# Attention-value epilogue reworked from one unit at a time to pairs, with the PSUM output bank split into four 128-column rooms

A Trainium2 kernel in raw Bass, reviewed for correctness before it was run.

## The reference

~~~python
import numpy as np
import jax
import jax.numpy as jnp
def _softmax(x, axis=-1):
    return jax.nn.softmax(x, axis=axis)
def _gelu(x):
    return jax.nn.gelu(x, approximate=True)
def _silu(x):
    return jax.nn.silu(x)
def _sigmoid(x):
    return jax.nn.sigmoid(x)
def _layernorm(x, axis=-1, eps=1e-05):
    m = jnp.mean(x, axis=axis, keepdims=True)
    v = jnp.var(x, axis=axis, keepdims=True)
    return (x - m) / jnp.sqrt(v + eps)
def _scatter_add(tgt, idx, src, axis=0):
    return tgt.at[idx].add(src)
def _segment_sum(src, seg, n):
    return jax.ops.segment_sum(src, seg, n)
kernel_name = 'mk_prb_d1_jaxref_r8_5cb91b'
def setup_inputs(seed: int=0):
    np.random.seed(seed)
    _w = jnp.asarray
    def _L0_attn_setup():
        import jax, jax.numpy as jnp
        import numpy as np
        NUM_HEADS = 16
        key = jax.random.key(seed)
        ks = jax.random.split(key, 11)
        B, S, D = (4, 128, 128)
        M = 128
        hd = D // NUM_HEADS
        s = 0.02
        return {'x': jax.random.normal(ks[0], (B, S, D), jnp.float32), 'Wq': jax.random.normal(ks[1], (D, D), jnp.float32) * s, 'bq': jax.random.normal(ks[2], (D,), jnp.float32) * s, 'Wk': jax.random.normal(ks[3], (D, D), jnp.float32) * s, 'bk': jax.random.normal(ks[4], (D,), jnp.float32) * s, 'Wv': jax.random.normal(ks[5], (D, D), jnp.float32) * s, 'bv': jax.random.normal(ks[6], (D,), jnp.float32) * s, 'Wo': jax.random.normal(ks[7], (D, D), jnp.float32) * s, 'bo': jax.random.normal(ks[8], (D,), jnp.float32) * s, 'rel_k': jax.random.normal(ks[9], (2 * M + 1, hd), jnp.float32), 'rel_v': jax.random.normal(ks[10], (2 * M + 1, hd), jnp.float32)}
    _L0_attn_in = _L0_attn_setup()
    def _L0_ffn_setup():
        import jax, jax.numpy as jnp
        import numpy as np
        EPS = 1e-05
        def _quantize(W):
            gamma = jnp.mean(jnp.abs(W))
            return jnp.clip(jnp.round(W / (gamma + EPS)), -1.0, 1.0)
        key = jax.random.key(seed)
        k_x, k_w1, k_b1, k_w2, k_b2 = jax.random.split(key, 5)
        n_embd = 128
        d_ff = 4 * n_embd
        B, S = (4, 512)
        bound1 = 1.0 / np.sqrt(n_embd)
        bound2 = 1.0 / np.sqrt(d_ff)
        x = jax.random.normal(k_x, (B, S, n_embd), dtype=jnp.float32)
        W1 = jax.random.uniform(k_w1, (d_ff, n_embd), jnp.float32, -bound1, bound1)
        b1 = jax.random.uniform(k_b1, (d_ff,), jnp.float32, -bound1, bound1)
        W2 = jax.random.uniform(k_w2, (n_embd, d_ff), jnp.float32, -bound2, bound2)
        b2 = jax.random.uniform(k_b2, (n_embd,), jnp.float32, -bound2, bound2)
        return {'x': x, 'W1': W1, 'b1': b1, 'W2': W2, 'b2': b2}
    _L0_ffn_in = _L0_ffn_setup()
    _d = {'L0_attn_x': _L0_attn_in['x'], 'L0_attn_Wq': _L0_attn_in['Wq'], 'L0_attn_bq': _L0_attn_in['bq'], 'L0_attn_Wk': _L0_attn_in['Wk'], 'L0_attn_bk': _L0_attn_in['bk'], 'L0_attn_Wv': _L0_attn_in['Wv'], 'L0_attn_bv': _L0_attn_in['bv'], 'L0_attn_Wo': _L0_attn_in['Wo'], 'L0_attn_bo': _L0_attn_in['bo'], 'L0_attn_rel_k': _L0_attn_in['rel_k'], 'L0_attn_rel_v': _L0_attn_in['rel_v'], 'L0_ffn_W1': _L0_ffn_in['W1'], 'L0_ffn_b1': _L0_ffn_in['b1'], 'L0_ffn_W2': _L0_ffn_in['W2'], 'L0_ffn_b2': _L0_ffn_in['b2']}
    _x0 = _d['L0_attn_x']
    _d['L0_attn_x'] = jax.random.normal(jax.random.fold_in(jax.random.key(seed), 1), (16, 256, 128), dtype=_x0.dtype)
    del _x0
    return _d
def reference(L0_attn_x, L0_attn_Wq, L0_attn_bq, L0_attn_Wk, L0_attn_bk, L0_attn_Wv, L0_attn_bv, L0_attn_Wo, L0_attn_bo, L0_attn_rel_k, L0_attn_rel_v, L0_ffn_W1, L0_ffn_b1, L0_ffn_W2, L0_ffn_b2):
    def _L0_attn_ref(x, Wq, bq, Wk, bk, Wv, bv, Wo, bo, rel_k, rel_v):
        import jax, jax.numpy as jnp
        import numpy as np
        NUM_HEADS = 16
        B, S, D = x.shape
        H = NUM_HEADS
        hd = D // H
        M = (rel_k.shape[0] - 1) // 2
        def proj(W, b):
            return (x @ W.T + b).reshape(B, S, H, hd).transpose(0, 2, 1, 3)
        q = proj(Wq, bq)
        k = proj(Wk, bk)
        v = proj(Wv, bv)
        r = jnp.arange(S)
        idx = jnp.clip(r[None, :] - r[:, None], -M, M) + M
        rpk = rel_k[idx]
        rpv = rel_v[idx]
        content = jnp.einsum('bhqd,bhkd->bhqk', q, k)
        relative = jnp.einsum('bhqd,qkd->bhqk', q, rpk)
        scores = (content + relative) / jnp.sqrt(jnp.float32(hd))
        w = jax.nn.softmax(scores, axis=-1)
        out = jnp.einsum('bhqk,bhkd->bhqd', w, v) + jnp.einsum('bhqk,qkd->bhqd', w, rpv)
        out = out.transpose(0, 2, 1, 3).reshape(B, S, D)
        return out @ Wo.T + bo
    def _L0_ffn_ref(x, W1, b1, W2, b2):
        import jax, jax.numpy as jnp
        import numpy as np
        EPS = 1e-05
        def _quantize(W):
            gamma = jnp.mean(jnp.abs(W))
            return jnp.clip(jnp.round(W / (gamma + EPS)), -1.0, 1.0)
        Wq1 = _quantize(W1)
        Wq2 = _quantize(W2)
        h = jax.nn.relu(jnp.einsum('bsd,fd->bsf', x, Wq1) + b1)
        out = jnp.einsum('bsf,df->bsd', h, Wq2) + b2
        return out
    x = L0_attn_x
    xn = _layernorm(x, axis=-1)
    x = x + _L0_attn_ref(xn, L0_attn_Wq, L0_attn_bq, L0_attn_Wk, L0_attn_bk, L0_attn_Wv, L0_attn_bv, L0_attn_Wo, L0_attn_bo, L0_attn_rel_k, L0_attn_rel_v) + _L0_ffn_ref(xn, L0_ffn_W1, L0_ffn_b1, L0_ffn_W2, L0_ffn_b2)
    return x
_drawn_inputs = setup_inputs
def setup_inputs(seed=0):
    import zlib
    import numpy as np
    out = dict(_drawn_inputs(seed))
    spreads = {}
    factors = {'L0_attn_Wq': 8.0,
     'L0_attn_bq': 8.0,
     'L0_attn_Wk': 8.0,
     'L0_attn_bk': 200.0,
     'L0_attn_Wv': 21.439,
     'L0_attn_bv': 198.814,
     'L0_attn_Wo': 8.0,
     'L0_attn_bo': 200.0,
     'L0_attn_rel_k': 8.0,
     'L0_attn_rel_v': 8.0,
     'L0_ffn_b1': 8.0,
     'L0_ffn_b2': 200.0}
    for name, (base, spread) in spreads.items():
        noise = np.random.default_rng([zlib.crc32(name.encode()), seed]).standard_normal(out[name].shape)
        drawn = base * np.exp(spread * noise) if base else spread * noise
        out[name] = jnp.asarray(drawn.astype(out[name].dtype))
    for name, factor in factors.items():
        out[name] = (out[name] * factor).astype(out[name].dtype)
    return out
~~~

## The kernel before

This version passed the check below.

Parts that the change does not touch are left out, as marked.

~~~python
import math
from contextlib import ExitStack
import numpy as np
import concourse.bass as bass
from concourse import mybir
F32 = mybir.dt.float32
F16 = mybir.dt.float16
BF16 = mybir.dt.bfloat16
U32 = mybir.dt.uint32
ALU = mybir.AluOpType
ACT = mybir.ActivationFunctionType
X_AXIS = mybir.AxisListType.X
B, S, D = 16, 256, 128
H = 16
HD = D // H
M = 128
NREL = 2 * M + 1
FF = 4 * D
P = 128
TOK = B * S
KH = S // P
FT = FF // P
G, HH = 4, 4
PARTS = 3
KR = PARTS * 32
QN = 32
NQB = S // QN
J, Q0 = 4, 8
BG = B // 8
UNITS = B
COLS = H * QN
CH = 4
NCH = TOK // (CH * P)
VD = HH * HD
VC = 2 * VD
RC = PARTS * HD
QH = QN // 2
LO = COLS // 2
REL_PARTS = (4,) * 8
EW = 2 * S - J
ESTART = EW - S
PAD = S - 1 - M
NU = 2 * S - P
LN_EPS = 1e-5
Q_EPS = 1e-5
SCALE = 1.0 / math.sqrt(HD)
# ... lines 47 to 50 left out
def layer_kernel(nc, x, wqT, bq, wkT, bk, wvT, bv, woT, bo, rel_kT, rel_v, w1T, b1, w2T, b2, out):
    ctx = ExitStack()
    with ctx:
        def sb(name, shape, dt):
            return ctx.enter_context(nc.sbuf_tensor(name, shape, dt))
        def sem(name):
            return ctx.enter_context(nc.semaphore(name))
        q_dram = nc.dram_tensor("q_dram", (2, D, TOK), F16, kind="Internal").ap()
        qr_dram = nc.dram_tensor("qr_dram", (2, D, TOK), F16, kind="Internal").ap()
        relv_dram = nc.dram_tensor("relv_dram", (2 * S, HD), F32, kind="Internal").ap()
        y_dram = nc.dram_tensor("y_dram", (P, TOK // P, D), F32, kind="Internal").ap()
        rel_dram = nc.dram_tensor("rel_dram", (BG * NQB, G, 2, 4, 32, P), F32, kind="Internal").ap()
# ... lines 63 to 141 left out
        ps_s = ctx.enter_context(nc.psum_tensor("ps_s", [P, 2, KH, COLS], F32))
        ps_t = ctx.enter_context(nc.psum_tensor("ps_t", [P, 512], F32))
        ps_o = ctx.enter_context(nc.psum_tensor("ps_o", [P, 512], F32))
        ps_r = ctx.enter_context(nc.psum_tensor("ps_r", [P, 512], F32))
        ps_y = ctx.enter_context(nc.psum_tensor("ps_y", [P, 512], F32))
# ... lines 147 to 156 left out
def load_rel_queries(eng, v, qb, bg):
    for s in range(PARTS):
        src = query_source(v["qr_dram"], s, bg)
        for k in range(4):
            rows = slice(32 * s + HD * k, 32 * s + HD * k + HD)
            own = src.rearrange("h d n c -> d h n c")[:, :, bass.ds(qb, 1), 64 * k:64 * k + 64][:, :, 0, :]
            eng.dma_start(v["qrel"][rows, :, k, :], own).then_inc(v["qrel_in"], 16)
def load_queries(eng, v, qb, bg):
    for s in range(PARTS):
        src = query_source(v["q_dram"], s, bg)
        for k in range(4):
            rows = slice(32 * s + HD * k, 32 * s + HD * k + HD)
            own = src.rearrange("(g k) d n c -> k d g n c", k=HH)[k, :, :, bass.ds(qb, 1), :][:, :, 0, :]
            eng.dma_start(v["qbd"][rows, bg, :, k, :], own).then_inc(v["q_in"][bg], 16)
def stack_keys(eng, v, i, signal):
    cols = bass.ds(i * (2 * CH * P), 2 * CH * P)
# ... lines 173 to 175 left out
def save_rest(eng, v, i, signal):
    own = bass.ds(i * (2 * CH), 2 * CH)
    eng.dma_start(v["y_dram"][:, own, :], v["x_sb"][:, own, :]).then_inc(signal, 16)
def save_natural(eng, v, i):
    bg, part = i // BG, i % BG
# ... lines 181 to 187 left out
def down_part(nc, v, bank, fs, hid_used):
    for f in fs:
# ... lines 190 to 194 left out
        if hid_used is not None:
            ins.then_inc(hid_used, 1)
def add_bias(nc, v, bank, which):
    return nc.tensor.matmul(bank.rearrange("p (t n) -> p t n", t=CH), v["pick"][0:64, :],
# ... lines 199 to 207 left out
def build_first(nc, v):
# ... lines 209 to 222 left out
    E_CHUNK, GV_CHUNKS, BY_Q_CHUNK = 2, (3, 4, 5), 6
    GROUPS = ((0,), (1,), (2, 3), (4, 5), (6, 7))
    ctx = ExitStack()
    with ctx:
        def sem(name):
            return ctx.enter_context(nc.semaphore(name))
# ... lines 229 to 255 left out
        def _(sp):
# ... lines 257 to 266 left out
            for t, src in ((bvb, "bv"), (bobb, "bo"), (bo2b, "b2")):
                sp.dma_start(t, v[src].rearrange("(o d) -> o d", o=1).to_broadcast([P, D])).then_inc(row_in, 16)
            sp.dma_start(x_sb[:, 2 * CH:half, :], x_t[:, 2 * CH:half, :]).then_inc(x_in[2], 16)
            sp.dma_start(x_sb[:, half:, :], x_t[:, half:, :]).then_inc(x_in[3], 16)
            sp.dma_start(relv_dram[0:PAD, :], v["rel_v"][0:1, :].to_broadcast([PAD, HD])).then_inc(relv_out, 16)
            sp.dma_start(relv_dram[PAD:PAD + NREL, :], v["rel_v"][:, :]).then_inc(relv_out, 16)
            sp.dma_start(relv_dram[PAD + NREL:2 * S, :],
                         v["rel_v"][NREL - 1:NREL, :].to_broadcast([2 * S - PAD - NREL, HD])).then_inc(relv_out, 16)
            sp.wait_ge(relv_out, 48)
            win = bass.AP(tensor=relv_dram.tensor, offset=0, ap=[[HD, P], [1, NU * HD]])
# ... lines 277 to 313 left out
        def _(act):
# ... lines 315 to 321 left out
            def copy_xT(c):
                act.wait_ge(xnT_ready, c + 1)
                wait(act, v_ready, c - 1)
                nc.scalar.activation(xT[:, c % 2, :], ps_t[:, :], ACT.Copy).then_inc(xT_ready, 1)
                nc.scalar.activation(xT16[:, c % 2, 0, :], ps_t[:, :], ACT.Copy).then_inc(xhi_ready, 1)
            def hidden(c, f):
                act.wait_ge(h_ready, c * FT + f + 1)
                wait(act, hlo_ready[1 - f // 2], FT // 2 * (c + f // 2 - 1) + f % 2 + 1)
                nc.scalar.activation(hf[:, f % 2, :], ps_s[:, 0, f % 2, :], ACT.Relu, bias=bcol[:, 2 + f:3 + f])
                wait(act, hid_used, (c - 1) * FT + f + 1)
                nc.scalar.activation(hid[:, 0, f, :], ps_s[:, 0, f % 2, :], ACT.Relu,
                                     bias=bcol[:, 2 + f:3 + f]).then_inc(hhi_ready, 1)
# ... lines 334 to 344 left out
            def normalize(c):
                act.wait_ge(rstd_ready, group_of(c) + 1)
                wait(act, xnT_ready, c - 1)
                for t in range(CH):
                    last = nc.scalar.activation(xn[:, c % 2, t, :], x_sb[:, c * CH + t, :], ACT.Identity,
# ... lines 350 to 381 left out
        @block.gpsimd
        def _(pool):
            nc.gpsimd.memset(identf[:, :], 0.0).then_inc(zero_ready, 1)
            nc.gpsimd.memset(onesf, 1.0).then_inc(ones_ready, 1)
            nc.gpsimd.memset(neghalf[:, :], -0.5).then_inc(ones_ready, 1)
            pool.wait_ge(zero_ready, 1)
            nc.gpsimd.affine_select(out=identf[:, :], in_=identf[:, :], compare_op=ALU.not_equal, fill=1.0, base=0,
                                    pattern=[[-1, P]], channel_multiplier=1).then_inc(ident_ready, 1)
            pool.wait_ge(ones_ready, 2)
            def inverse_deviation(g):
                members = GROUPS[g]
                pool.wait_ge(var_ready, g + 1)
                own = slice(members[0] % 2, members[0] % 2 + len(members))
                nc.gpsimd.tensor_tensor(rstd[:, own, :].rearrange("p a t -> p (a t)"),
                                        vare[:, own, :].rearrange("p a t -> p (a t)"),
                                        neghalf[:, 0:CH * len(members)], ALU.pow).then_inc(power_ready, 1)
                pool.wait_ge(power_ready, g + 1)
                nc.gpsimd.tensor_tensor(shift[:, own, :].rearrange("p a t -> p (a t)"),
                                        mv[:, own, :, :].rearrange("p a t n -> p (a t) n")[:, :, 0],
                                        rstd[:, own, :].rearrange("p a t -> p (a t)"), ALU.mult).then_inc(rstd_ready, 1)
            def residues(part, s, c):
                pool.wait_ge((nat_hi_ready, nat_lo_ready)[s], c + 1)
                own = part.rearrange("p (n j x q y) -> p n j x q y", n=NQB, j=J, x=B // 2, y=2)[:, :, :, c, :, :]
                for b in range(2):
# ... lines 406 to 408 left out
            def hidden_low(c, f):
                pool.wait_ge(hhi_ready, c * FT + f + 1)
                nc.gpsimd.tensor_tensor(hid[:, 1, f, :], hf[:, f % 2, :], hid[:, 0, f, :], ALU.subtract).then_inc(hlo_ready[0], 1)
            nc.gpsimd.memset(v["qbd"][:, :, :, :, :].rearrange("p s g h c -> p (s g h c)").bitcast(F32), 0.0).then_inc(zero_q, 1)
# ... lines 413 to 415 left out
            for c in range(NCH):
# ... lines 417 to 425 left out
                if c == E_CHUNK:
                    pool.wait_ge(qlo_ready, c + 1)
                    pool.wait_ge(e_hi_ready, 1)
                    nc.gpsimd.tensor_tensor(e4[32:64, :], eraw[32:64, :], e4[32:64, :], ALU.subtract).then_inc(v["e_ready"], 1)
                    pool.wait_ge(v["e_ready"], 1)
                if c in GV_CHUNKS:
                    j = GV_CHUNKS.index(c)
                    pool.wait_ge(gv_hi_ready, j + 1)
                    nc.gpsimd.tensor_tensor(gv[:, third(j), 2 * HD:RC], gvraw[:, third(j), :], gv[:, third(j), 0:HD], ALU.subtract)
                if c == BY_Q_CHUNK:
                    pool.wait_ge(v["qrel_in"], 16 * PARTS * 4)
                    pool.wait_ge(nat_out[0], 32)
                    for part in range(2):
                        half_pair(nc, v, 0, part)
        @block.vector
        def _(dve):
            done = [0]
            def step(ins):
                done[0] = done[0] + 1
                ins.then_inc(dve_step, 1)
                dve.wait_ge(dve_step, done[0])
            def sums(c):
# ... lines 448 to 465 left out
            def query_low(c):
                dve.wait_ge(nat_hi_ready, c + 1)
                for b in range(2):
                    hi, lo = (q_nat[c // 2][:, s, :, 2 * (c % 2) + b, :] for s in range(2))
                    ins = nc.vector.scalar_tensor_tensor(
                        out=lo, in0=ps_o[:, S * b:S * b + S].rearrange("p (n q) -> p n q", q=QN),
                        scalar=bcol[:, 0:1], in1=hi, op0=ALU.add, op1=ALU.subtract)
                ins.then_inc(nat_lo_ready, 1)
            def add_hidden(c):
                dve.wait_ge(f_ready, c + 1)
# ... lines 476 to 540 left out
            for c in range(NCH):
# ... lines 542 to 554 left out
                if c == 0:
                    ternary(1, w2_ready)
                    dve.wait_ge(pad_in, 32)
                    mid = PAD + M
                    nc.vector.tensor_copy(eraw[:, 0:mid], rcol[:, 0:1].to_broadcast([KR, mid])).then_inc(pads_ready, 1)
                    nc.vector.tensor_copy(eraw[:, mid:], rcol[:, 1:2].to_broadcast([KR, EW - mid])).then_inc(pads_ready, 1)
        @block.tensor
        def _(pe):
            def transpose(c):
                pe.wait_ge(xn_ready, c + 1)
                wait(pe, xlo_ready, c)
                for t in range(CH):
                    ins = nc.tensor.transpose(ps_t[:, P * t:P * t + P], xn[:, c % 2, t, :], identf[:, :])
                ins.then_inc(xnT_ready, 1)
            def up(c, f):
                wait(pe, hhi_ready, c * FT + f - 1)
                for x in range(2):
                    ins = nc.tensor.matmul(ps_s[:, 0, f % 2, :], w16[:, 0, P * f:P * f + P], xT16[:, c % 2, x, :],
                                           start=(x == 0), stop=(x == 1))
                ins.then_inc(h_ready, 1)
            def down(c, f):
                if f == 0:
                    wait(pe, y_ready, c)
                pe.wait_ge(hlo_ready[f // 2], FT // 2 * c + f % 2 + 1)
                down_part(nc, v, ps_f, (f,), hid_used)
            pe.wait_ge(ones_ready, 2)
            pe.wait_ge(wabs_ready, 1)
            nc.tensor.matmul(ps_f[:, 0:2], onesf, wabs[:, :], start=True, stop=True).then_inc(gamma_ready, 1)
            pe.wait_ge(ident_ready, 1)
            transpose(0)
            pe.wait_ge(w_in, 48)
            for c in range(NCH):
                pe.wait_ge(xT_ready, c + 1)
                wait(pe, nat_lo_ready, c)
                nc.tensor.matmul(ps_o[:, :], wqkv[:, 0, :], xT[:, c % 2, :], start=True, stop=True).then_inc(q_ready, 1)
                if c == 0:
                    pe.wait_ge(w1_ready, 1)
# ... lines 592 to 605 left out
                up(c, 3)
                wait(pe, klo_ready, c)
                nc.tensor.matmul(ps_r[:, :], wqkv[:, 1, :], xT[:, c % 2, :], start=True, stop=True).then_inc(k_ready, 1)
                if c < NCH - 1:
                    transpose(c + 1)
                wait(pe, v_copied, 2 * c)
                if c == 0:
                    pe.wait_ge(wv_ready, 1)
# ... lines 614 to 618 left out
def build_main(nc, v):
# ... lines 620 to 627 left out
    PIECE = 8 * QN // 4
    NDMA = PARTS * 4
    LOADS = G
    HALVES = (((2, 1), (3, 0)), ((3, 1),), (), (), ((0, 0),), ((0, 1),), ((1, 0), (1, 1)), ((2, 0),))
    y_dram, out, ps_t = v["y_dram"], v["out"], v["ps_t"]
    OUT_PARTS = [(bg, qh) for qh in range(KH) for bg in range(BG)]
    NT = TOK // P
# ... lines 635 to 638 left out
    ALL = NQB * UNITS
    ctx = ExitStack()
    with ctx:
        def sem(name):
            return ctx.enter_context(nc.semaphore(name))
# ... lines 644 to 681 left out
            for g in groups:
                src = rel_dram[m, g, half].rearrange("j (y d) (h n) -> (d h) j y n", d=HD, h=HH)
                eng.dma_start(land[32 * g:32 * g + 32, m % 2, 4 * half:4 * half + 4, :, :], src).then_inc(last_in[half], 16)
        def block_of_att(m):
            qb, bg = m // BG, m % BG
            return attT[:, 8 * bg:8 * bg + 8, QN * qb:QN * qb + QN].rearrange("p b (x s) -> p x b s", x=8)
        def landed(m, part):
            return land[:, m % 2, :, part, :].rearrange("p x (s b) -> p x b s", b=8)
        def reciprocals(m):
            return rrden[:, m % 2, :].rearrange("p (x s b) -> p x b s", x=8, b=8)
        def unit(qb, k):
            if k < 0 and isinstance(qb, int) and qb == 0:
                return None
            return (qb - 1, k + UNITS) if k < 0 else (qb, k)
        @block.gpsimd
        def _(pool):
            def low_part(qb, k):
                pool.wait_ge(hi_ready, UNITS * qb + k + 1)
                nc.gpsimd.tensor_tensor(probs[:, k // 8, 1, 1, k % 8, :], p32[:, k % 2, 1, :],
                                        probs[:, k // 8, 0, 1, k % 8, :], ALU.subtract).then_inc(lo1_ready, 1)
            def add_high(m):
                pool.wait_ge(out_summed, 8 * (m + 1))
                pool.wait_ge(land_in[m % 2], 16 * LOADS * (m // 2 + 1))
                nc.gpsimd.tensor_tensor(block_of_att(m), block_of_att(m), landed(m, 0), ALU.add).then_inc(att_hi_added, 1)
            def add_low(m):
                pool.wait_ge(att_hi_added, m + 1)
                nc.gpsimd.tensor_tensor(block_of_att(m), block_of_att(m), landed(m, 2), ALU.add).then_inc(att_lo_added, 1)
            def normalize(m):
                pool.wait_ge(att_lo_added, m + 1)
                pool.wait_ge(rrden_ready, 4 * (m + 1))
                nc.gpsimd.tensor_tensor(block_of_att(m), block_of_att(m),
                                        reciprocals(m), ALU.mult).then_inc(att_ready, 1)
            def body(qb, last):
                for k in range(UNITS):
                    n = UNITS * qb + k
                    su = qb * BG + k // 8 + (k % 8 >= 4)
                    for x, half in HALVES[k % 8] if 0 < su < NQB * BG else ():
                        pool.wait_ge(qrel_in, (su + 1) * (16 * NDMA))
                        pool.wait_ge(scores_ready, 8 * (su - 1) + 2 * x + 2)
                        pool.wait_ge(maxT_ready, n + 1)
                        half_pair(nc, v, x, half)
                    if unit(qb, k - 1):
                        if n + 1 < ALL:
                            pool.wait_ge(half_copied, n + 2)
                            pool.wait_ge(scores_ready, n + 2)
                        low_part(*unit(qb, k - 1))
                    for steps, stage in (((25, 25), add_high), ((27, 27), add_low), ((29, 33), normalize)):
# ... lines 729 to 740 left out
        def _(sp):
            save_natural(sp, v, NCH // 2 - 1)
            def load_out_weights(g):
                for h in range(HH):
                    sp.dma_start(wo_sb[32 * g + h:32 * g + 32:HH, :], v["woT"][32 * g + HD * h:32 * g + HD * h + HD, :]).then_inc(wo_in, 16)
            def save_relative(m, half):
                sp.wait_ge(rel_moved, 2 * m + half + 1)
# ... lines 748 to 757 left out
            def body(qb, last):
                for bg in range(BG):
# ... lines 760 to 768 left out
                    if su == 1:
                        sp.wait_ge(rest_added, 1)
                        save_rest(sp, v, NCH // 2 - 1, v["y_last"])
                    wait(sp, scores_ready, 8 * (su - 1))
                    if su == 1:
                        sp.wait_ge(nat_out[0], 64)
# ... lines 775 to 813 left out
        def _(pe):
            def scores(qb, k):
# ... lines 816 to 819 left out
                if isinstance(qb, int) and qb == 0 and S * k == (NCH - 2) * CH * P:
                    pe.wait_ge(v["kst_last"], 16 * PARTS * G)
                for kh in range(KH):
                    wait(pe, (exp0_ready, exp_ready)[kh], UNITS * qb + k - 1)
                    bank = ps_s[:, k % 2, kh, :]
                    for g in range(G):
                        rhs = qbd[:, k // 8, g, :, QN * (k % 8):QN * (k % 8) + QN]
                        nc.tensor.matmul(bank[:, P * g:P * g + P], kst[:, g, S * k + P * kh:S * k + P * kh + P], rhs,
                                         start=(g == 0), stop=False, skip_group_check=True)
                    for q in range(Q0):
                        rhs = qrel_by_q[:, k % 8 // 2, q, :, k % 2]
                        first = ESTART - QN * qb + P * kh - J * q
                        ins = nc.tensor.matmul(bank.rearrange("p (h q j) -> p h q j", q=Q0, j=J)[:, :, q, :], e4[:, first:first + P],
                                               rhs.rearrange("p (h j) -> p h j", j=J),
                                               start=False, stop=(q == Q0 - 1), skip_group_check=True)
                    ins.then_inc((half_ready, scores_ready)[kh], 1)
            def pv(qb, k):
                n = UNITS * qb + k
                pe.wait_ge(hi_ready, n + 1)
                pe.wait_ge(lo0_ready, n + 1)
                pe.wait_ge(lo1_ready, n + 1)
                wait(pe, own_ready, n)
                for kh in range(KH):
                    for x, low in ((0, 0), (1, 0), (0, 1)):
                        for g in range(G):
                            val = v_sb[:, KH * k + kh, g, VD * low:VD * low + VD]
                            ins = nc.tensor.matmul(ps_o[32 * g:32 * g + 32, 0:P], val, probs[:, k // 8, x, kh, k % 8, P * g:P * g + P],
                                                   start=(kh == 0 and x == 0 and low == 0), stop=(kh == KH - 1 and low == 1),
                                                   skip_group_check=True)
                ins.then_inc(pv_ready, 1)
            def relative(qb, bg, part):
                first, last = sum(REL_PARTS[:part]), sum(REL_PARTS[:part + 1])
                if first % QH == 0:
                    wait(pe, rel_moved, 2 * (BG * qb + bg) + first // QH)
                if first == 0 and qb == 0 and bg == 0:
                    pe.wait_ge(rel_zero, 1)
                if first == 0:
                    pe.wait_ge(lo0_ready, UNITS * qb + 8 * bg + 8)
                    pe.wait_ge(lo1_ready, UNITS * qb + 8 * bg + 8)
                s = part % 4
                own = slice(P * s, P * s + P)
                for kh in range(KH):
                    for x in range(2):
                        rows = (RC, 2 * HD)[x]
                        for j in range(4):
                            q = first - 4 * s + 4 * j + s
                            part_of = probs[:, bg, x, kh, :, :].rearrange("p b (g q h) -> p (b g) q h", g=G, h=HH)[:, :, q, :]
                            ins = nc.tensor.matmul(ps_r[32 * j:32 * j + rows, own], gv[:, P * kh + S - 1 - q - QN * qb, 0:rows], part_of,
                                                   start=(first % QH == 0 and kh == 0 and x == 0), stop=(kh == KH - 1 and x == 1),
                                                   skip_group_check=True)
                if last % QH == 0:
                    ins.then_inc(rel_ready, 1)
            def relative_step(qb, k):
                if qb == NQB - 1 and 9 <= k < 13:
                    relative(qb, 0, 2 * (k - 9))
                    relative(qb, 0, 2 * (k - 9) + 1)
                for bg in range(BG):
                    for back in range(2):
                        part = k + UNITS * back - (9 + 8 * bg)
                        if qb - back == NQB - 1:
                            continue
                        if 0 <= part < len(REL_PARTS) and not (back and isinstance(qb, int) and qb == 0):
                            relative(qb - back, bg, part)
            def project(m):
                bg, qh = OUT_PARTS[m]
                if m == 0:
                    pe.wait_ge(wo_in, 16 * H)
                    pe.wait_ge(exp_ready, ALL - 1)
                pe.wait_ge(att_ready, (BG * NQB // KH, BG * NQB - 2)[qh])
                if m == 1:
                    pe.wait_ge(exp_ready, ALL)
                if m == 2:
                    pe.wait_ge(mcol_ready, ALL)
                    pe.wait_ge(own_ready, ALL)
                wait(pe, last_ready, (0, 2 + 2 * bg)[qh])
                for half in range(2):
                    wait(pe, y_sum_ready, 2 * (m - 3) + half + 1 if m == 3 else 0)
                    for b in range(4):
                        b0 = 8 * bg + 4 * half + b
                        ins = nc.tensor.matmul(banks[m][half][:, P * b:P * b + P], attT[:, b0, P * qh:P * qh + P], wo_sb,
                                               start=True, stop=True)
                    ins.then_inc(out_ready, 1)
            def body(qb, last):
                for k in range(UNITS):
                    n = UNITS * qb + k
                    pe.wait_ge(max_ready, n + 1)
                    wait(pe, mcol_ready, n)
                    for g in range(G):
                        ins = nc.tensor.transpose(ps_tb[:, g, :], mx[:, P * g:P * g + P], identb[:, :])
                    ins.then_inc(maxT_ready, 1)
                    if k < UNITS - 1:
                        scores(qb, k + 1)
                    elif not last:
                        scores(qb + 1, 0)
                    if qb == 0 and k == 0:
# ... lines 915 to 917 left out
                    for kh in range(KH):
                        for g in range(G):
                            ins = nc.tensor.matmul(ps_s[:, k % 2, kh, P * g:P * g + P],
                                                   mcol[:, k % 2, g:g + 1].to_broadcast([P, P]), negid[:, :],
                                                   start=False, stop=(g == G - 1), skip_group_check=True)
                        ins.then_inc((shifted0, shifted)[kh], 1)
                    if unit(qb, k - 2):
                        pv(*unit(qb, k - 2))
# ... lines 926 to 940 left out
        def _(act):
            def copy_half(qb, k):
                n = UNITS * qb + k
                act.wait_ge(half_ready, n + 1)
                wait(act, max_ready, n)
                nc.scalar.activation(s0[:, :], ps_s[:, k % 2, 0, :], ACT.Copy).then_inc(half_copied, 1)
            def move_relative(qb, bg, half):
                done = 2 * (BG * qb + bg) + half + 1
                act.wait_ge(rel_ready, done)
                wait(act, rel_out[half], 16 * (BG * qb + bg))
                nc.scalar.activation(rT[:, half, :].rearrange("p (h s b) -> p h s b", h=H, b=8),
                                     ps_r[:, :].rearrange("p (s b h) -> p h s b", s=4, h=H), ACT.Copy).then_inc(rel_moved, 1)
            def exponentials(qb, k):
                n = UNITS * qb + k
                act.wait_ge(shifted0, n + 1)
                wait(act, lo0_ready, n)
                heads_last(ps_y[:, :], k, 0).then_inc(exp0_ready, 1)
                act.wait_ge(shifted, n + 1)
                wait(act, lo1_ready, n - 1)
                heads_last(p32[:, k % 2, 1, :], k, 1).then_inc(exp_ready, 1)
            def heads_last(dst, k, kh):
                return nc.scalar.activation(dst.rearrange("p (g q h) -> p g q h", g=G, h=HH),
                                            ps_s[:, k % 2, kh, :].rearrange("p (g h q) -> p g q h", g=G, h=HH), ACT.Exp, scale=SCALE)
            def high_part(qb, k, kh):
                n = UNITS * qb + k
                if kh == 0:
                    act.wait_ge(exp0_ready, n + 1)
                    if k % 8 == 0:
                        wait(act, rel_ready, 2 * (BG * qb + k // 8 - 1))
                    if qb == 0 and k == 0:
                        act.wait_ge(v["y_out"], 16 * (NCH // 2 - 1))
# ... lines 972 to 978 left out
                nc.scalar.activation(probs[:, k // 8, 0, kh, k % 8, :], (ps_y[:, :], p32[:, k % 2, 1, :])[kh],
                                     ACT.Copy).then_inc((hi0_ready, hi_ready)[kh], 1)
            def body(qb, last):
                for k in range(UNITS):
# ... lines 983 to 996 left out
            copy_half(0, 0)
            loop(act, body)
            exponentials(NQB - 1, UNITS - 1)
            high_part(NQB - 1, UNITS - 1, 0)
            high_part(NQB - 1, UNITS - 1, 1)
            move_relative(NQB - 1, 1, 0)
            move_relative(NQB - 1, 1, 1)
            act.wait_ge(att_ready, BG * NQB - 2)
            for half in range(2):
                load_last(act, half, range(2, 4))
        @block.vector
        def _(dve):
            def maximum(qb, k):
                n = UNITS * qb + k
                dve.wait_ge(half_copied, n + 1)
                dve.wait_ge(scores_ready, n + 1)
                nc.vector.tensor_tensor(mx[:, :], s0[:, :], ps_s[:, k % 2, 1, :], ALU.max).then_inc(max_ready, 1)
            def low_part(qb, k):
                dve.wait_ge(hi0_ready, UNITS * qb + k + 1)
                nc.vector.tensor_tensor(probs[:, k // 8, 1, 0, k % 8, :], ps_y[:, :],
                                        probs[:, k // 8, 0, 0, k % 8, :], ALU.subtract).then_inc(lo0_ready, 1)
            def own_heads(qb, k):
                n = UNITS * qb + k
                dve.wait_ge(pv_ready, n + 1)
                wait(dve, out_summed, n - 1)
                nc.vector.tensor_tensor(own[:, k % 2, :].rearrange("p (q h) -> p q h", h=HH), ps_o[:, 0:P].rearrange("p (q h) -> p q h", h=HH),
                                        hmask[:, :].rearrange("p (o h) -> p o h", o=1).to_broadcast([P, QN, HH]),
                                        ALU.mult).then_inc(own_ready, 1)
            def sum_heads(qb, k):
                dve.wait_ge(own_ready, UNITS * qb + k + 1)
                if qb == 0 and k == 12:
                    dve.wait_ge(nat_out[1], 64)
                nc.vector.tensor_reduce(attT[:, k, QN * qb:QN * qb + QN], own[:, k % 2, :].rearrange("p (q h) -> p q h", h=HH),
                                        X_AXIS, ALU.add).then_inc(out_summed, 1)
            def denominators(m, piece):
                if m == BG * NQB - 1:
                    dve.wait_ge(last_in[piece // 2], 16 * G)
                elif piece == 0:
                    dve.wait_ge(land_in[m % 2], 16 * LOADS * (m // 2 + 1))
                if piece == 0:
                    wait(dve, att_ready, m - 1)
                part = slice(PIECE * piece, PIECE * piece + PIECE)
                nc.vector.reciprocal(rrden[:, m % 2, part].rearrange("p (x n) -> p x n", x=2),
                                     land[:, m % 2, 2 * piece:2 * piece + 2, 1, :]).then_inc(rrden_ready, 1)
            def body(qb, last):
                for k in range(UNITS):
                    n = UNITS * qb + k
                    dve.wait_ge(maxT_ready, n + 1)
                    wait(dve, shifted, n - 1)
                    nc.vector.tensor_reduce(mcol[:, k % 2, :], ps_tb, X_AXIS, ALU.max).then_inc(mcol_ready, 1)
                    if qb == 0 and k == 1:
                        dve.wait_ge(rest_ready, 1)
                        own = bass.ds(TOK // P - CH, CH)
                        nc.vector.tensor_tensor(v["x_sb"][:, own, :], ps_r[:, :].rearrange("p (t n) -> p t n", t=CH),
                                                v["x_sb"][:, own, :], ALU.add).then_inc(rest_added, 1)
                        dve.wait_ge(rest_added, 1)
                        nc.vector.memset(ps_r[:, :], 0.0).then_inc(rel_zero, 1)
                    if unit(qb, k - 3):
                        own_heads(*unit(qb, k - 3))
                    if unit(qb, k - 1):
                        low_part(*unit(qb, k - 1))
                    if k < UNITS - 1:
                        maximum(qb, k + 1)
                    elif not last:
                        maximum(qb + 1, 0)
                    for piece in range(4):
                        m = stage_at(qb, k, (25 + piece, 26 + 2 * piece))
                        if m is not None:
                            denominators(m, piece)
                    if unit(qb, k - 3):
                        sum_heads(*unit(qb, k - 3))
            maximum(0, 0)
            loop(dve, body)
            def finish_half(m, half):
                done = 2 * (m - (BG * NQB - BG)) + half + 1
                x = slice(4 * half, 4 * half + 4)
                sums = block_of_att(m)[:, x]
                for piece in range(2):
                    denominators(m, 2 * half + piece)
                dve.wait_ge(out_summed, 8 * (m + 1))
                nc.vector.tensor_tensor(sums, sums, landed(m, 0)[:, x], ALU.add).then_inc(last_hi_added, 1)
                dve.wait_ge(last_hi_added, done)
                nc.vector.tensor_tensor(sums, sums, landed(m, 2)[:, x], ALU.add).then_inc(last_lo_added, 1)
                dve.wait_ge(last_lo_added, done)
                dve.wait_ge(rrden_ready, 4 * m + 2 * half + 2)
                nc.vector.tensor_tensor(sums, sums, reciprocals(m)[:, x], ALU.mult).then_inc(last_ready, 1)
            def add_rest(m):
                bg, qh = OUT_PARTS[m]
                dve.wait_ge(y_in[m], 16)
                for half in range(2):
                    dve.wait_ge(out_ready, 2 * m + half + 1)
                    b0 = 8 * bg + 4 * half
                    nc.vector.tensor_tensor(y_v[:, qh, b0:b0 + 4, :], banks[m][half].rearrange("p (b n) -> p b n", b=4),
                                            y_v[:, qh, b0:b0 + 4, :], ALU.add).then_inc(y_sum_ready, 1)
            own_heads(NQB - 1, UNITS - 3)
            sum_heads(NQB - 1, UNITS - 3)
            low_part(NQB - 1, UNITS - 1)
            own_heads(NQB - 1, UNITS - 2)
            sum_heads(NQB - 1, UNITS - 2)
            for piece in range(4):
                denominators(BG * NQB - 3, piece)
            own_heads(NQB - 1, UNITS - 1)
            sum_heads(NQB - 1, UNITS - 1)
            add_rest(0)
            for half in range(2):
                finish_half(BG * NQB - 2, half)
            add_rest(1)
            finish_half(BG * NQB - 1, 0)
            add_rest(2)
            finish_half(BG * NQB - 1, 1)
            add_rest(3)
def kernel(**inputs):
    import concourse.bacc as bacc
    from concourse.bass_utils import run_bass_kernel_spmd
    names = {"L0_attn_x": "x", "L0_attn_Wq": "wqT", "L0_attn_bq": "bq", "L0_attn_Wk": "wkT", "L0_attn_bk": "bk",
             "L0_attn_Wv": "wvT", "L0_attn_bv": "bv", "L0_attn_Wo": "woT", "L0_attn_bo": "bo",
             "L0_attn_rel_k": "rel_kT", "L0_attn_rel_v": "rel_v", "L0_ffn_W1": "w1T", "L0_ffn_b1": "b1",
             "L0_ffn_W2": "w2T", "L0_ffn_b2": "b2"}
    nc = bacc.Bacc("TRN2", target_bir_lowering=False, num_devices=1)
    arrays, args = {}, {}
    for name, short in names.items():
        a = np.asarray(inputs[name])
        a = np.ascontiguousarray(a.T if short.endswith("T") else a)
        arrays[f"in_{short}"] = a
        args[short] = nc.dram_tensor(f"in_{short}", a.shape, mybir.dt.from_np(a.dtype), kind="ExternalInput").ap()
    out = nc.dram_tensor("out", (B, S, D), F32, kind="ExternalOutput").ap()
# ... lines 1123 to 1126 left out
~~~

## The change

The change halves the number of VectorE instructions that mask and sum the per-head attention outputs, by handling two units per instruction. `pv` now writes unit n into one of four 128-column rooms of the `ps_o` bank, so TensorE can run ahead while VectorE still has an earlier pair to read. `own_pair` masks two rooms at once and `sum_pair` reduces both into two neighbouring rows of `attT`. The semaphores `own_ready` and `out_summed` now count pairs, and every wait shown on them is rescaled.

~~~diff
--- before.py
+++ after.py
@@ -699,9 +699,9 @@
                 pool.wait_ge(hi_ready, UNITS * qb + k + 1)
                 nc.gpsimd.tensor_tensor(probs[:, k // 8, 1, 1, k % 8, :], p32[:, k % 2, 1, :],
                                         probs[:, k // 8, 0, 1, k % 8, :], ALU.subtract).then_inc(lo1_ready, 1)
             def add_high(m):
-                pool.wait_ge(out_summed, 8 * (m + 1))
+                pool.wait_ge(out_summed, 4 * (m + 1))
                 pool.wait_ge(land_in[m % 2], 16 * LOADS * (m // 2 + 1))
                 nc.gpsimd.tensor_tensor(block_of_att(m), block_of_att(m), landed(m, 0), ALU.add).then_inc(att_hi_added, 1)
             def add_low(m):
                 pool.wait_ge(att_hi_added, m + 1)
@@ -837,14 +837,15 @@
                 n = UNITS * qb + k
                 pe.wait_ge(hi_ready, n + 1)
                 pe.wait_ge(lo0_ready, n + 1)
                 pe.wait_ge(lo1_ready, n + 1)
-                wait(pe, own_ready, n)
+                wait(pe, own_ready, (n - 4) // 2 + 1)
+                room = slice(P * (n % 4), P * (n % 4) + P)
                 for kh in range(KH):
                     for x, low in ((0, 0), (1, 0), (0, 1)):
                         for g in range(G):
                             val = v_sb[:, KH * k + kh, g, VD * low:VD * low + VD]
-                            ins = nc.tensor.matmul(ps_o[32 * g:32 * g + 32, 0:P], val, probs[:, k // 8, x, kh, k % 8, P * g:P * g + P],
+                            ins = nc.tensor.matmul(ps_o[32 * g:32 * g + 32, room], val, probs[:, k // 8, x, kh, k % 8, P * g:P * g + P],
                                                    start=(kh == 0 and x == 0 and low == 0), stop=(kh == KH - 1 and low == 1),
                                                    skip_group_check=True)
                 ins.then_inc(pv_ready, 1)
             def relative(qb, bg, part):
@@ -889,9 +890,9 @@
                 if m == 1:
                     pe.wait_ge(exp_ready, ALL)
                 if m == 2:
                     pe.wait_ge(mcol_ready, ALL)
-                    pe.wait_ge(own_ready, ALL)
+                    pe.wait_ge(own_ready, ALL // 2)
                 wait(pe, last_ready, (0, 2 + 2 * bg)[qh])
                 for half in range(2):
                     wait(pe, y_sum_ready, 2 * (m - 3) + half + 1 if m == 3 else 0)
                     for b in range(4):
@@ -1014,20 +1015,23 @@
             def low_part(qb, k):
                 dve.wait_ge(hi0_ready, UNITS * qb + k + 1)
                 nc.vector.tensor_tensor(probs[:, k // 8, 1, 0, k % 8, :], ps_y[:, :],
                                         probs[:, k // 8, 0, 0, k % 8, :], ALU.subtract).then_inc(lo0_ready, 1)
-            def own_heads(qb, k):
-                n = UNITS * qb + k
-                dve.wait_ge(pv_ready, n + 1)
-                wait(dve, out_summed, n - 1)
-                nc.vector.tensor_tensor(own[:, k % 2, :].rearrange("p (q h) -> p q h", h=HH), ps_o[:, 0:P].rearrange("p (q h) -> p q h", h=HH),
-                                        hmask[:, :].rearrange("p (o h) -> p o h", o=1).to_broadcast([P, QN, HH]),
+            def own_pair(qb, k):
+                pair = (UNITS * qb + k) // 2
+                dve.wait_ge(pv_ready, 2 * pair + 2)
+                wait(dve, out_summed, pair)
+                at = 2 * P * (pair % 2)
+                nc.vector.tensor_tensor(own[:, :, :].rearrange("p s (q h) -> p (s q) h", h=HH),
+                                        ps_o[:, at:at + 2 * P].rearrange("p (q h) -> p q h", h=HH),
+                                        hmask[:, :].rearrange("p (o h) -> p o h", o=1).to_broadcast([P, 2 * QN, HH]),
                                         ALU.mult).then_inc(own_ready, 1)
-            def sum_heads(qb, k):
-                dve.wait_ge(own_ready, UNITS * qb + k + 1)
-                if qb == 0 and k == 12:
+            def sum_pair(qb, k):
+                dve.wait_ge(own_ready, (UNITS * qb + k) // 2 + 1)
+                if qb == 0 and k == 13:
                     dve.wait_ge(nat_out[1], 64)
-                nc.vector.tensor_reduce(attT[:, k, QN * qb:QN * qb + QN], own[:, k % 2, :].rearrange("p (q h) -> p q h", h=HH),
+                nc.vector.tensor_reduce(attT[:, k - 1:k + 1, QN * qb:QN * qb + QN],
+                                        own[:, :, :].rearrange("p s (q h) -> p s q h", h=HH),
                                         X_AXIS, ALU.add).then_inc(out_summed, 1)
             def denominators(m, piece):
                 if m == BG * NQB - 1:
                     dve.wait_ge(last_in[piece // 2], 16 * G)
@@ -1050,10 +1054,8 @@
                         nc.vector.tensor_tensor(v["x_sb"][:, own, :], ps_r[:, :].rearrange("p (t n) -> p t n", t=CH),
                                                 v["x_sb"][:, own, :], ALU.add).then_inc(rest_added, 1)
                         dve.wait_ge(rest_added, 1)
                         nc.vector.memset(ps_r[:, :], 0.0).then_inc(rel_zero, 1)
-                    if unit(qb, k - 3):
-                        own_heads(*unit(qb, k - 3))
                     if unit(qb, k - 1):
                         low_part(*unit(qb, k - 1))
                     if k < UNITS - 1:
                         maximum(qb, k + 1)
@@ -1062,19 +1064,20 @@
                     for piece in range(4):
                         m = stage_at(qb, k, (25 + piece, 26 + 2 * piece))
                         if m is not None:
                             denominators(m, piece)
-                    if unit(qb, k - 3):
-                        sum_heads(*unit(qb, k - 3))
+                    if k % 2 and unit(qb, k - 2):
+                        own_pair(*unit(qb, k - 2))
+                        sum_pair(*unit(qb, k - 2))
             maximum(0, 0)
             loop(dve, body)
             def finish_half(m, half):
                 done = 2 * (m - (BG * NQB - BG)) + half + 1
                 x = slice(4 * half, 4 * half + 4)
                 sums = block_of_att(m)[:, x]
                 for piece in range(2):
                     denominators(m, 2 * half + piece)
-                dve.wait_ge(out_summed, 8 * (m + 1))
+                dve.wait_ge(out_summed, 4 * (m + 1))
                 nc.vector.tensor_tensor(sums, sums, landed(m, 0)[:, x], ALU.add).then_inc(last_hi_added, 1)
                 dve.wait_ge(last_hi_added, done)
                 nc.vector.tensor_tensor(sums, sums, landed(m, 2)[:, x], ALU.add).then_inc(last_lo_added, 1)
                 dve.wait_ge(last_lo_added, done)
@@ -1087,17 +1090,13 @@
                     dve.wait_ge(out_ready, 2 * m + half + 1)
                     b0 = 8 * bg + 4 * half
                     nc.vector.tensor_tensor(y_v[:, qh, b0:b0 + 4, :], banks[m][half].rearrange("p (b n) -> p b n", b=4),
                                             y_v[:, qh, b0:b0 + 4, :], ALU.add).then_inc(y_sum_ready, 1)
-            own_heads(NQB - 1, UNITS - 3)
-            sum_heads(NQB - 1, UNITS - 3)
             low_part(NQB - 1, UNITS - 1)
-            own_heads(NQB - 1, UNITS - 2)
-            sum_heads(NQB - 1, UNITS - 2)
             for piece in range(4):
                 denominators(BG * NQB - 3, piece)
-            own_heads(NQB - 1, UNITS - 1)
-            sum_heads(NQB - 1, UNITS - 1)
+            own_pair(NQB - 1, UNITS - 1)
+            sum_pair(NQB - 1, UNITS - 1)
             add_rest(0)
             for half in range(2):
                 finish_half(BG * NQB - 2, half)
             add_rest(1)
~~~

## The check

The check is the build for the chip, then a run in the instruction-level simulator with its race detector on. The run must end, and the outputs must be finite and agree with the reference within bounds. The ways it can end:

A. it passes
B. a data race: two accesses to the same memory (SBUF, PSUM or DRAM) that nothing orders, a PSUM bank conflict among them
C. a semaphore race: a wait that different increments can meet, or an increment or clear that is not ordered with a wait and can change what the wait sees
D. deadlock or hang: instructions wait on each other for ever, whether the build finds the cycle, the simulator stops, or the run times out
E. NaN or inf turns up in an output or on the way
F. wrong values: finite, but they differ from the reference by more than the check allows
G. a read of memory that was never written or still holds another tile's data, or an access out of bounds
H. the build refuses the kernel: no space, an operand or instruction that the hardware rules do not allow, or a check of the builder such as low-precision accumulation
I. the chip stops the program with an error

## The review, before the run

**Highest risk: the `ps_o` bank, written by TensorE and read by VectorE.**
`ps_o` is `[P, 512]` F32, which is 2 KiB per partition and so exactly one bank. The four rooms differ in columns only, and each `pv` writes all four quadrants (`ps_o[32 * g:32 * g + 32, room]`).

The PSUM page of the Trainium skill says two engines may not be in the same bank and quadrant at once, disjoint columns included. Rooms therefore give byte safety but no bank safety.

The old `wait(pe, own_ready, n)` kept the engines apart. The new `wait(pe, own_ready, (n - 4) // 2 + 1)` only protects the room being reused. Before pv(2p+2) it asks for p finished pairs, so pair p may still be in flight.

*Inside the loop* another chain closes this.
- At odd iteration n, VectorE runs `own_pair` for units n-3 and n-2.
- `sum_pair` then waits on `own_ready`, so the mask has completed before the `mcol` reduce of iteration n+1 issues.
- TensorE reads `mcol` in the shift matmuls of iteration n+1, before pv(n-1). The wait for that read is in elided lines, but the read needs it.
- Hence pv(n-1) follows the pair's read. Even iterations have no `own_pair`.

*After the loop* the chain is gone.
- VectorE iteration 127 runs mcol(127), low_part(126), then `own_pair` for pair 62 (units 124 and 125). That pair starts at `pv_ready` 126, when pv(125) ends, and reads columns 0:256.
- TensorE still owes pv(126). It waits for `hi_ready` 127, `lo0_ready` 127, `lo1_ready` 127 and `own_ready` (126-4)//2+1 = 62.
- Pair 62 raises `own_ready` to 63, so 62 does not cover it.
- `lo0_ready` 127 comes from low_part(126), which precedes `own_pair` in that iteration. The other two semaphores come from ScalarE and GpSimd and do not depend on pair 62.
- So pv(126) writes columns 256:384 of the bank that pair 62 is reading. The end of pv(125) releases pair 62, and pv(126) comes later on TensorE, so they may overlap in time as well.

pv(127) is safe: its `lo0_ready` 128 comes from low_part(127), after pair 62.

The doubt is the elided TensorE tail. If `relative(NQB - 1, 1, ...)` ran before pv(126), its wait for `lo0_ready` 128 would order the two. The old VectorE tail read unit 126 before `denominators(13)`, which suggests pv(126) comes first.

**Counts.**
- `own_pair` runs 7 times for qb 0, 8 times for each of seven later qb, and once at the end: 64 = ALL // 2. This matches `pe.wait_ge(own_ready, ALL // 2)`.
- Block m holds pairs 4m to 4m+3, so `4 * (m + 1)` is right in `add_high` and `finish_half`.
- Room reuse is right: n = 4 and 5 need one pair, n = 6 and 7 need two.

**`own` buffer.** Both halves are rewritten per pair. `wait(dve, out_summed, pair)` asks for all earlier sums. Safe.

**Deadlock.** `own_pair` at the end of iteration n needs pv(n-2) from TensorE iteration n. That needs mcol(n), low_part(n-2), and ScalarE and GpSimd work, all earlier. `out_summed` arrives no later than before within the loop. No cycle found.

**Shapes.** In `own`, s steps 128 and q steps 4 over 32, so `(s q)` merges to 64 by 4. `ps_o[:, at:at + 2 * P]` and the `hmask` broadcast match. `attT[:, k - 1:k + 1, ...]` is [P, 2, 32] against a reduced [P, 2, 32, 4]. The mask has only one PSUM operand.

**Written bits.** A new start clears bits across the bank and quadrant but leaves data. Other rooms are already complete, and accumulation never interleaves between rooms.

**`attT` aliasing.** The `nat_out[1]` wait moves from k == 12 to k == 13, the pair that first writes row 12. Safe.

**Numerics.** Same products and sums, same order.

**Least trusted:** `wait(pe, own_ready, (n - 4) // 2 + 1)` at n = 126.

A 0.23, B 0.67, C 0.02, D 0.03, E 0.005, F 0.02, G 0.01, H 0.01, I 0.005
Forecast: B

## The result

The version failed with a data race.

~~~text
PsumBankConflict: PSUM bank conflict (core 0): PE WRITE(ps_o) and the earlier DVE READ(ps_o) both use PSUM bank 5, partitions 0-31, and nothing orders them: the earlier instruction is DVE instruction #723 and engine PE is only synchronized with DVE instructions through #722. Two engines may not access one 2048-byte PSUM bank within the same 32-partition quadrant at the same time, reads included and whether or not their bytes overlap (here partitions 0-127 on DVE and 0-31 on PE): the bank is one single-ported RAM per partition and the hardware does not arbitrate. On trn2 the NEFF runs to completion and NRT reports TRAINIUM_NC_ERROR_TYPE_PSUM_COLLISION (NRT_EXEC_COMPLETED_WITH_ERR, code 1004), a colliding read can return corrupted data and a colliding Activation or DVE write is mostly dropped; measured for every pairing of a PE write, an Activation read or write and a DVE read or write in one block, clean across quadrants and across banks. Order the two with a semaphore wait, or put them on different banks. (neuron-cc's scheduler fences such pairs, in a pass concourse does not run; Tile serializes the accesses to each PSUM bank.)
Prior Instruction I-17398 : DVE TensorTensor wait:S[out_summed]>=62 out=[dt.float32@own_set:[[256, 128], [1, 256]]] in=[dt.float32@ps_o_set:[[512, 128], [1, 256]], dt.float32@hmask_set:[[4, 128], [0, 64], [1, 4]]] op=AluOpType.mult  update:S[own_ready]++1
Current Instruction I-13984 :  PE Matmult wait:S[own_ready]>=62 out=[dt.float32@ps_o_set+256:[[512, 32], [1, 128]]] in=[dt.float16@big_set+19456:[[32768, 128], [1, 128]], dt.float16@v_sb_set+7168:[[8192, 128], [1, 32]]] start_tensor_calc=True stop_tensor_calc=False tile_size=(128, 32) tile_position=(0, 0) 
~~~

## The repair

A later version passed the same check. Against the failing version:

~~~diff
--- before.py
+++ after.py
@@ -832,20 +832,20 @@
                         ins = nc.tensor.matmul(bank.rearrange("p (h q j) -> p h q j", q=Q0, j=J)[:, :, q, :], e4[:, first:first + P],
                                                rhs.rearrange("p (h j) -> p h j", j=J),
                                                start=False, stop=(q == Q0 - 1), skip_group_check=True)
                     ins.then_inc((half_ready, scores_ready)[kh], 1)
             def pv(qb, k):
                 n = UNITS * qb + k
                 pe.wait_ge(hi_ready, n + 1)
                 pe.wait_ge(lo0_ready, n + 1)
                 pe.wait_ge(lo1_ready, n + 1)
-                wait(pe, own_ready, (n - 4) // 2 + 1)
-                room = slice(P * (n % 4), P * (n % 4) + P)
+                wait(pe, own_ready, n // 2)
+                room = slice(P * (n % 2), P * (n % 2) + P)
                 for kh in range(KH):
                     for x, low in ((0, 0), (1, 0), (0, 1)):
                         for g in range(G):
                             val = v_sb[:, KH * k + kh, g, VD * low:VD * low + VD]
                             ins = nc.tensor.matmul(ps_o[32 * g:32 * g + 32, room], val, probs[:, k // 8, x, kh, k % 8, P * g:P * g + P],
                                                    start=(kh == 0 and x == 0 and low == 0), stop=(kh == KH - 1 and low == 1),
                                                    skip_group_check=True)
                 ins.then_inc(pv_ready, 1)
             def relative(qb, bg, part):
@@ -1014,21 +1014,20 @@
                 nc.vector.tensor_tensor(mx[:, :], s0[:, :], ps_s[:, k % 2, 1, :], ALU.max).then_inc(max_ready, 1)
             def low_part(qb, k):
                 dve.wait_ge(hi0_ready, UNITS * qb + k + 1)
                 nc.vector.tensor_tensor(probs[:, k // 8, 1, 0, k % 8, :], ps_y[:, :],
                                         probs[:, k // 8, 0, 0, k % 8, :], ALU.subtract).then_inc(lo0_ready, 1)
             def own_pair(qb, k):
                 pair = (UNITS * qb + k) // 2
                 dve.wait_ge(pv_ready, 2 * pair + 2)
                 wait(dve, out_summed, pair)
-                at = 2 * P * (pair % 2)
                 nc.vector.tensor_tensor(own[:, :, :].rearrange("p s (q h) -> p (s q) h", h=HH),
-                                        ps_o[:, at:at + 2 * P].rearrange("p (q h) -> p q h", h=HH),
+                                        ps_o[:, 0:2 * P].rearrange("p (q h) -> p q h", h=HH),
                                         hmask[:, :].rearrange("p (o h) -> p o h", o=1).to_broadcast([P, 2 * QN, HH]),
                                         ALU.mult).then_inc(own_ready, 1)
             def sum_pair(qb, k):
                 dve.wait_ge(own_ready, (UNITS * qb + k) // 2 + 1)
                 if qb == 0 and k == 13:
                     dve.wait_ge(nat_out[1], 64)
                 nc.vector.tensor_reduce(attT[:, k - 1:k + 1, QN * qb:QN * qb + QN],
                                         own[:, :, :].rearrange("p s (q h) -> p s q h", h=HH),
                                         X_AXIS, ALU.add).then_inc(out_summed, 1)
~~~

## Which parts matter

Each of these was run through the same check:

- only the part of the repair at lines 841 to 842 (from `wait(pe, own_ready, (n - 4) // 2 + 1)`) of the failing version: gave wrong values ("output 0 (16, 256, 128): relative error 5.642e-02 (under 2e-2 is asked for); farthest at (11, 81, 118): -249.11875915527344 for -198.29664611816406")
- only the part of the repair at lines 1023 to 1025 (from `at = 2 * P * (pair % 2)`) of the failing version: failed with a data race, as before

## Why

`ps_o` is `[P, 512]` F32, which fills one 2 KiB PSUM bank. The four rooms of `room = slice(P * (n % 4), P * (n % 4) + P)` divide that bank by columns only. Each `pv` writes all four 32-partition quadrants through `ps_o[32 * g:32 * g + 32, room]`. Disjoint rooms therefore protect the bytes but not the bank.

The line at fault is `wait(pe, own_ready, (n - 4) // 2 + 1)`. It waits only until the room about to be rewritten has been read. Before pv(2p+2) it asks for p finished pairs, so pair p may still be reading.

The message identifies the two instructions:
- The VectorE read waits on `out_summed` >= 62, so `pair` is 62, covering units 124 and 125. Then `at = 2 * P * (pair % 2)` is 0, which matches the unshifted operand of 256 columns.
- The TensorE write waits on `own_ready` >= 62, so n is 126 or 127. Its output is at +256, so n % 4 is 2 and n is 126.
- The `v_sb` offset agrees. n = 126 is qb 7, k 14, and `KH * k` is 28. A partition of `v_sb` holds 8192 elements over 32 such rows, or 256 each, and 28 × 256 = 7168.

The order of events is as follows. The last matmul of pv(125) raises `pv_ready` to 126, which is what pair 62 waits for. pv(126) needs `hi_ready`, `lo0_ready` and `lo1_ready` at 127 and `own_ready` at 62. `lo0_ready` 127 comes from `low_part` of unit 126, which VectorE issues before `own_pair` in the same trip. `own_ready` 62 is met once pair 61 is done, and pair 62 would make it 63. None of the four waits covers pair 62.

Earlier trips have a chain that this one lacks. VectorE issues `own_pair` for pair p at the end of trip 2p+3, `sum_pair` then waits on `own_ready` for it to finish, and the `mcol` reduction of trip 2p+4 comes after that wait. The shift matmuls of trip 2p+4 read that `mcol` before pv(2p+2). For p = 62 the trip would be 128, and there are only 128 trips, 0 to 127. That the conflict was reported at n = 126 and not before fits this. The TensorE wait for `mcol` lies in lines left out.

The repair replaces the wait with `wait(pe, own_ready, n // 2)`. At n = 126 and 127 it asks for 63, so pair 62 must have finished its read. In general pv(2p) waits for p pairs, and pair p waits for `pv_ready` 2p+2. In `pv` and `own_pair` the two engines then strictly take turns on the bank. This is a cure, not a way to quiet the check.

With two rooms in `pv`, VectorE must read `ps_o[:, 0:2 * P]` for every pair, and the part runs show it:
- With the `pv` part alone the race was gone, but values were wrong. Odd pairs still read columns 256:512, which `pv` no longer writes. The farthest element, (11, 81, 118), is batch 11, token 81: qb 2, n = 43, pair 21, an odd pair. Those columns probably held results of the earlier query matmul into `ps_o[:, :]`; the runs do not show this.
- With the VectorE part alone the race remained, since the wait was unchanged.

The `room` edit and the VectorE edit belong together and do not order anything. The two lines in `pv` were not run separately. Changing only the wait and keeping four rooms with `at` should also be correct by the code, with the extra rooms buying nothing; this was not run. The other rescaled counts were untouched by the repair, and the later version passes with them.

## On a chip

Yes, if the two accesses overlap in time: the PSUM page of the Trainium skill says the hardware does not arbitrate between engines in one bank and quadrant, that the run ends with status 1004, and that a colliding read mostly returns wrong data. The tool message agrees on the first two and says that a colliding read can return corrupted data. Overlap is plausible because both become possible once pv(125) ends, but pv(126) also waits on ScalarE and GpSimd, the TensorE tail is left out, and no chip run is shown.

## The review in hindsight

The review chose B and named the exact pair of instructions: pv(126) against `own_pair` for pair 62, with columns 256:384 written and 0:256 read. The message confirms each of these.

Two steps decided it. The first was treating `ps_o` as one bank, so that rooms give "byte safety but no bank safety". The second was not stopping at the steady state. The review found that the `mcol` reduction of the next trip orders the engines inside the loop, and then asked which trip has no successor. Its line that `lo0_ready` 127 "comes from low_part(126), which precedes `own_pair` in that iteration" ruled out one possible cover, and its next sentence ruled out the other two semaphores.

Its remaining doubt was a wait for `lo0_ready` 128 ahead of pv(126) in the TensorE tail. That rested on lines left out, so the doubt was fair. The message shows TensorE synchronized only through the VectorE instruction just before the read, so no such wait came first. No real flaw is visible.

## What to carry to other kernels

When one PSUM bank is split into rooms so that a producer can run ahead, the waits must still keep the two engines from using one bank and quadrant at the same time, because on trn2 simultaneous accesses collide there even in disjoint columns. Writing while the other engine reads needs separate banks or quadrants. When a wait is loosened, find what orders the engines in its place and check it again at the last trip and in the tail, where a chain through the next trip no longer exists. When the layout of a shared buffer changes, change writer and reader together: here the writer's side alone gave wrong values.
